# A change to a kernel

A Trainium2 kernel in raw Bass. Each change is traced through the code before it is run; then its result is given, and at the end why.

## The inputs

The reference program's inputs, by name, type and shape:

~~~text
x: float32 [6250, 128]
src: int32 [200000]
dst: int32 [200000]
edge_weight: float32 [200000]
L0_gnn_weight: float32 [3, 128, 128]
L0_gnn_w_ih: float32 [384, 128]
L0_gnn_w_hh: float32 [384, 128]
L0_gnn_b_ih: float32 [384]
L0_gnn_b_hh: float32 [384]
L1_gnn_W0: float32 [128, 128]
L1_gnn_b0: float32 [128]
L1_gnn_W1: float32 [128, 128]
L1_gnn_b1: float32 [128]
L1_gnn_W2: float32 [128, 128]
L1_gnn_b2: float32 [128]
~~~

## The kernel

This version passes the check below. Parts that the changes do not touch are left out, as marked.

~~~python
from contextlib import ExitStack
import concourse.bass as bass
from concourse import mybir
F32 = mybir.dt.float32
I32 = mybir.dt.int32
I16 = mybir.dt.int16
F16 = mybir.dt.float16
BF16 = mybir.dt.bfloat16
ALU = mybir.AluOpType
ACT = mybir.ActivationFunctionType
P = 128
N_NODES = 6250
N_EDGES = 200000
N_LAYERS = 3
# ... lines 15 to 22 left out
TILES = -(-N_NODES // P)
NODES = TILES * P
FULL = N_NODES // P
TAIL = N_NODES - FULL * P
GROUPS = 14
GW = NODES // GROUPS
SUB = GW // 4
PARTS = GW // SUB
STRIPS = NODES // SUB
WIDE = TILES + 1
ROW = TILES * SUB
SIZE = STRIPS * P * ROW
SLAB_TILES = [(0, 13), (13, 25), (25, 37), (37, 49)]
# ... lines 36 to 45 stand in the diff
WIN = 2
SLOTS = P
SHARE = SLOTS // WIN
OWN = SHARE - 1
LANES = 112
GATHERS = NODES // WIN // LANES
# ... lines 52 to 55 left out
LEAPS = -(-N_EDGES // LEAP)
LAST_LEAP = (N_EDGES - REACH) // LEAP
assert LAST_LEAP * LEAP + REACH == N_EDGES and REACH >= LEAP + SHARE
AHEAD_SPANS = 4
BATCH = 8
BUFS = 2
# ... lines 62 to 65 left out
SPAN = WIN * LANES
STRIP_BATCHES = SUB // WIN // BATCH
STRIPS_PER_GATHER = SPAN // SUB
BATCHES = STRIPS_PER_GATHER * STRIP_BATCHES
GATES_AT = 1
FIRST_BATCH = 1
PAIRS = GROUPS // 2
# ... lines 73 to 79 stand in the diff
CHUNKS = [(c, min(CHUNK, TILES - c)) for c in range(0, TILES, CHUNK)]
# ... lines 81 to 86 stand in the diff
    with ctx:
        def sb(name, shape, dt=F32):
            return ctx.enter_context(nc.sbuf_tensor(name, shape, dt))
        def sem(name):
            return ctx.enter_context(nc.semaphore(name))
        adj_w = nc.dram_tensor("adj_w", [SIZE + P], F32).ap()
# ... lines 93 to 99 stand in the diff
            return adj[0:SIZE].rearrange("(u p e) -> p u e", p=P, e=ROW)
        xT = sb("xT", [P, NODES])
        shared = sb("shared", [P, NODES + 6 * GW])
        resT = shared[:, 0:NODES]
        def gate_buffer(i):
            return shared[:, NODES + i * GW:NODES + (i + 1) * GW]
        Y = sb("Y", [P, TILES, P])
        ring_flat = sb("ring", [P, (WIN * STRIPS_PER_GATHER + 1) * ROW])[:, :]
        ident = sb("ident", [P, P])
        aggS = [gate_buffer(0), gate_buffer(1)]
# ... lines 110 to 138 left out
        bases = sb("bases", [LANES, WIN, GATHERS + AHEAD_SPANS])
        firsts_s = sb("firsts_s", [LANES, LEAPS], I16)
        counted = late[0:LANES, 0:LEAPS // 2].bitcast(BF16)
# ... lines 142 to 179 left out
        ps = ctx.enter_context(nc.psum_tensor("ps", [P, 8, 512], F32))
# ... lines 181 to 190 left out
        s_slab = [sem(f"s_slab{s}") for s in range(SLABS)]
        s_used = sem("s_used")
# ... lines 193 to 201 left out
        s_ye1 = sem("s_ye1")
# ... lines 203 to 207 left out
        s_evac = sem("s_evac")
        s_gate = sem("s_gate")
# ... lines 210 to 267 left out
        s_list = [sem(f"s_list{i}") for i in range(RUN_SPANS)]
        s_mask = sem("s_mask")
        s_rows = sem("s_rows")
        s_row = [sem(f"s_row{b}") for b in range(ROW_BUFS)]
        s_acc = sem("s_acc")
        s_flipr = sem("s_flipr")
# ... lines 274 to 292 left out
        OWN_TILES = 4
# ... lines 294 to 301 left out
        START = 1
        FREE = 2
        SC = 8
        SC_FIRST = 11
        STAT = 2 * PT + 2
        STAT1_AT = [0, 8, 18]
        STAT1 = 18
# ... lines 309 to 314 stand in the diff
            return per_first + NC * (l - 1) if l else 0
        strip_w = ring_flat[:, 0:2 * STRIPS_PER_GATHER * ROW].rearrange("p (r b h c) -> p r b h c", r=2, h=TILES, c=SUB)
        strip_h = ring_flat[:, 2 * STRIPS_PER_GATHER * ROW:(2 * STRIPS_PER_GATHER + 1) * ROW].bitcast(F16)\
            .rearrange("p (b h c) -> p b h c", h=TILES, c=SUB)
        ring = ring_flat[:, 0:SLABS * PARTS * SH * SUB].rearrange("p (s u h c) -> p s u h c", s=SLABS, u=PARTS, h=SH)
        ring_h = ring_flat[:, 0:HALVES * PARTS * HH * SUB].bitcast(F16)\
# ... lines 321 to 325 left out
        starts_at = [sum(widths[:i]) for i in range(len(widths) + 1)]
        assert starts_at[-1] <= NODES
        transposed, columns, stages, edges_now, hot_lo, hot, near = (shared[:, starts_at[i]:starts_at[i + 1]] for i in range(7))
        transposed = transposed.rearrange("p (k w) -> p k w", k=ROWS)
        columns = columns.bitcast(BF16).rearrange("p (b k w t) -> p b k w t", b=2, k=2 + WPARTS, t=2)
        edges_now = edges_now[0:LANES, :].rearrange("p (b e k) -> p b e k", b=2, k=3)
# ... lines 332 to 347 stand in the diff
            v = columns[:, par, kind, k * BATCH:(k + 1) * BATCH, :].rearrange("p w (o t) -> p w o t", o=1)
            return v.to_broadcast([P, BATCH, width // 2, 2])
        def every_window(iota, width):
            return iota[:, :].rearrange("p (o x t) -> p o x t", o=1, t=2).to_broadcast([P, BATCH, width // 2, 2])
        def stage(i, dt=F32):
            v = stages[0:LANES, i * SLOTS:(i + 1) * SLOTS]
# ... lines 354 to 363 left out
        AGG_BANK, COLUMN_BANK, RZ_BANK, IH_BANK = 4, 5, 6, 7
        agg_span = aggS[0][:, 0:SPAN]
        def natural(v):
            return v.rearrange("p (q d j) -> p q j d", d=WIN, j=UNIT)
        def in_units(v):
            return v.rearrange("p (q j d) -> p q d j", d=WIN, j=UNIT)
        def by_unit(v):
            return v.rearrange("p (q j d) -> p q j d", d=WIN, j=UNIT)
# ... lines 372 to 382 left out
        def _(sp):
# ... lines 384 to 386 left out
            sp.dma_start(Y[:, 0:FULL, :], x[0:FULL * P, :].rearrange("(t p) f -> p t f", p=P)).then_inc(s_in, 16)
            sp.dma_start(Y[0:TAIL, FULL, :], x[FULL * P:N_NODES, :]).then_inc(s_in, 16)
            sp.dma_start(gru_raw[:, 0:3, :], w_ih.rearrange("(c p) f -> p c f", p=P)).then_inc(s_in, 16)
            sp.dma_start(gru_raw[:, 3:6, :], w_hh.rearrange("(c p) f -> p c f", p=P)).then_inc(s_in, 16)
            for k, w in enumerate((W0, W1, W2)):
                sp.dma_start(w_raw[:, k, :], w).then_inc(s_in, 16)
# ... lines 393 to 407 stand in the diff
                             res_tile(PT * i, PT).rearrange("p (t f) -> p t f", f=P)).then_inc(s_out, 16)
            with sp.Fori(0, GATHERS // 2) as i:
                for par in range(2):
                    for b in range(STRIPS_PER_GATHER):
                        u = 2 * STRIPS_PER_GATHER * i + STRIPS_PER_GATHER * par + b
# ... lines 413 to 415 left out
                        sp.dma_start(strip_rows(adj_w)[bass.ds(u, 1), :, :].rearrange("o p e -> (o p) e"),
                                     strip_w[:, 1 - par, b, :, :].rearrange("p h c -> p (h c)"))\
                          .then_inc(s_sw[STRIPS_PER_GATHER * par + b], 16)
# ... lines 419 to 426 left out
            for buf in range(2):
                sp.wait_ge(s_near[buf], 16 * ((GATHERS + 4 - buf) // 2))
            sp.wait_ge(s_colv, COL_STEPS * (GATHERS + 1))
            sp.wait_ge(s_keep, 16)
            sp.wait_ge(s_fagg, GATHERS)
# ... lines 432 to 440 stand in the diff
                    sp.dma_start(ring_h[:, r, s, :, 0:h1 - h0, :].rearrange("p u h c -> p u (h c)"),
                                 strips(adj_h)[:, bass.ds(2 * PARTS * i + PARTS * r, PARTS), h0 * SUB:h1 * SUB])\
                      .then_inc(s_slab_h[HALVES * r + s], 16)
                for r in range(2):
                    for s in range(HALVES):
                        sp.wait_ge(s_used, SLABS * (N_LAYERS - 1) * DENSE + HALVES * r + s + 1)
# ... lines 447 to 501 left out
        def _(pool):
# ... lines 503 to 603 left out
            def prepare_spans(i):
                for par in range(2):
# ... lines 606 to 611 left out
                    if isinstance(t, int) and 0 <= t + 2 - (GATHERS - RUN_SPANS) < RUN_SPANS:
                        run = t + 2 - (GATHERS - RUN_SPANS)
                        pool.tensor_scalar(run_take[:, run:run + 1], take_now[:, 0:1], float(N_EDGES - RUN), None, ALU.min)\
                            .then_inc(s_start, 1)
                        pool.wait_ge(s_start, run + 1)
                    for d, k in enumerate(FETCH_AT):
                        pool.wait_ge(s_bmm, UNITS * (BUFS + BATCHES * t + k))
                        pool.sem_inc(s_mark_pool, 1)
                        gather(par, d)
                    make_columns(t + 1, 1 - par)
                    near_rows(t + 3, 1 - par)
                    pool.wait_ge(s_bmm, UNITS * (BUFS + BATCHES * t + NEAR_AT))
                    pool.sem_inc(s_mark_pool, 1)
                    gather_near(1 - par)
            with pool.Fori(0, GATHERS // 2 - 2) as i:
                prepare_spans(i)
            for i in range(GATHERS // 2 - 2, GATHERS // 2):
                prepare_spans(i)
            pool.wait_ge(s_steps, WIN * (GATHERS + 2))
# ... lines 631 to 649 stand in the diff
            with pool.If(fits):
                for b in range(STRIPS_PER_GATHER):
                    pool.wait_ge(s_sh[b], 16 * (1 + GATHERS))
                for run in range(RUN_SPANS):
                    pool.indirect_dma_start(out=run_edges[:, run, :, :].bitcast(I32).rearrange("p e k -> p (e k)"),
# ... lines 655 to 662 stand in the diff
                pool.wait_ge(s_zero, 16 * 2 * STRIPS)
                with pool.Fori(0, BLOCKS) as b:
                    pool.wait_ge(s_bv, START + BV * (b + 1))
                    pool.sem_inc(s_mark_pool, 1)
                    for adj, val, s in ((adj_w, w_sum, s_scw), (adj_c, count, s_scc)):
                        pool.indirect_dma_start(out=adj.rearrange("(e o) -> e o", o=1),
                                                out_offset=bass.IndirectOffsetOnAxis(ap=cell[:, 0:1], axis=0),
                                                in_=val[:, :], in_offset=None, compute_op=ALU.add).then_inc(s, 16)
# ... lines 671 to 674 left out
        def _(pe):
            pe.sem_inc(s_used, SLABS)
            pe.sem_inc(s_used_h, 2 * HALVES)
            pe.sem_inc(s_evac, FREE)
            pe.sem_inc(s_act, FREE)
            pe.sem_inc(s_gate, FREE)
# ... lines 681 to 688 left out
            def node_major(layer, w):
                for j, (c, n) in enumerate(CHUNKS):
                    pe.wait_ge(s_ye, START + NC * layer + max(j - 1, 0))
                    for k in range(n):
                        mm = pe.matmul(ps[:, 6 + j % 2, k * P:(k + 1) * P], xT[:, tile_cols(c + k)], w,
# ... lines 694 to 697 left out
            def node_chunks(layer, lo, hi, banks):
                for j in range(lo, hi):
                    c, n = CHUNKS[j]
                    users = [i for i in range(j) if banks[i] == banks[j]]
                    if users:
                        pe.wait_ge(s_ye, START + NC * (layer - 1) + users[-1] + 1)
                    if layer == 1:
                        pe.wait_ge(s_fgv, START + GV * min(((c + n) * P - 1) // SPAN + 1, GATHERS))
                    else:
                        pe.wait_ge(s_gv, START + GV * (((c + n) * P - 1) // GW + 1))
                    for k in range(n):
                        mm = pe.matmul(ps[:, banks[j], k * P:(k + 1) * P], xT[:, tile_cols(c + k)], gw[:, layer, :],
                                       start=True, stop=True)
                    mm.then_inc(s_yp, 1)
            def aggregate(n, bank, last=True, slabs=range(SLABS), chunks_of=None, chunks_in_bank=0,
                          skipped=0):
                pe.wait_ge(s_evac, n + 1)
                for s in slabs:
                    h0, h1 = SLAB_TILES[s]
                    pe.wait_ge(s_slab[s], 16 * (n - skipped + 1))
                    for h in range(h0, h1):
                        if chunks_of is not None and (h % CHUNK == 0 or h == h0):
                            pe.wait_ge(s_ye, START + NC * (chunks_of - 1) + max(h // CHUNK + 1, chunks_in_bank))
                        mm = pe.matmul(ps[:, bank, 0:GW], Y[:, h, :], ring[:, s, :, h - h0, :],
                                       start=(h == 0), stop=(last and h == TILES - 1))
                    mm.then_inc(s_used, 1)
            def gates(n, par, g):
                xg = xT[:, bass.ds(g * GW, GW)]
                pe.wait_ge(s_evac, FREE + n + 1)
                pe.wait_ge(s_rz, START + 2 * n)
                pe.wait_ge(s_gv, START + GV * (n - 1) + 2 if isinstance(n, int) else START + GV * n)
                for bank, c in ((2, 0), (3, 1)):
                    pe.matmul(ps[:, bank, 0:GW], wT[:, c, :], aggS[par], start=True, stop=False)
                    pe.matmul(ps[:, bank, 0:GW], wT[:, 3 + c, :], xg, start=False, stop=True)
                pe.matmul(ps[:, 4, 0:GW], wT[:, 2, :], aggS[par], start=True, stop=True)
                pe.matmul(ps[:, 5, 0:GW], wT[:, 5, :], xg, start=True, stop=True).then_inc(s_gate, 1)
# ... lines 734 to 748 left out
            def layer_norm(which):
# ... lines 750 to 757 left out
                for g in range(GROUPS):
                    pe.wait_ge(s_sq, which * GROUPS + g + 1)
                    mm = pe.matmul(ps[:, 2, 0:GW], row_averager[:, GROUPS - 1 - g:GROUPS - 1 - g + P], group(y_flat, g),
                                   start=(g == 0), stop=(g == GROUPS - 1))
                mm.then_inc(s_var, 1)
                pe.wait_ge(s_rec, which + 1)
                for g in range(GROUPS):
                    if g >= 4:
# ... lines 766 to 796 stand in the diff
                          chunks_in_bank=max(j + 1 for j in range(first + 1) if THIRD_BANKS[j] == 0))
                node_chunks(2, first + 1, NC, THIRD_BANKS)
                aggregate(n0, 0, slabs=range(2, SLABS), chunks_of=2, skipped=1)
                for i in range(PAIRS - 1):
                    aggregate(n0 + 2 * i + 1, 1, skipped=1)
                    if i == 0:
                        pe.wait_ge(s_sc, 2)
                        pe.matmul(ps[:, 6, 0:1], w_abs[:, :], x_top[:, :], start=True, stop=True).then_inc(s_bnd, 1)
# ... lines 805 to 818 stand in the diff
            def flip_sums(p, banks):
                pe.wait_ge(s_sum0, 2 * (p + 1))
                if p == 0:
# ... lines 822 to 826 left out
                else:
                    pe.wait_ge(s_ye1, START + 4 * PT)
                for bank, (k0, k1) in zip(banks, PAIR_CHUNKS):
                    for k in range(k0, k1):
                        mm = pe.transpose(ps[:, bank, (k - k0) * P:(k - k0 + 1) * P], xT[:, tile_cols(PT * p + k)],
                                          ident[:, :])
                mm.then_inc(s_flip0, 1)
            def first_messages(lo, hi):
                for c in range(lo, hi):
                    p, part = divmod(c, 2)
                    k0, k1 = PAIR_CHUNKS[part]
                    bank = Y_BANKS[c]
                    before = [b for b in range(c) if Y_BANKS[b] == bank]
                    if before:
                        q, earlier_part = divmod(before[-1], 2)
                        pe.wait_ge(s_ye1, START + PT * q + PAIR_CHUNKS[earlier_part][1])
                    elif bank == 1:
                        pe.wait_ge(s_evac, FREE + 2 * GROUPS)
                    elif bank >= 6:
                        pe.wait_ge(s_norm0, START + PT * (PAIRS - 2))
                    elif bank in (2, 3):
                        pe.wait_ge(s_rz, START + 2 * 2 * GROUPS)
                    elif bank in (4, 5):
                        pe.wait_ge(s_norm0, START + PT * (PAIRS - 1))
                    for k in range(k0, k1):
                        mm = pe.matmul(ps[:, bank, (k - k0) * P:(k - k0 + 1) * P], xT[:, tile_cols(PT * p + k)], wcur[:, :],
                                       start=True, stop=True)
                    mm.then_inc(s_yp1, 1)
            def messages(l):
                pe.wait_ge(s_norm0, START + TILES)
                for j, (c, n) in enumerate(CHUNKS):
                    if j >= 6:
                        pe.wait_ge(s_ye1, START + y_base(l, TILES) + j - 5)
                    pe.wait_ge(s_act, FREE + (l - 1) * GROUPS + ((c + n) * P - 1) // GW + 1)
                    for k in range(n):
                        mm = pe.matmul(ps[:, 2 + j % 6, k * P:(k + 1) * P], xT[:, tile_cols(c + k)],
                                       wT[:, 2 * N_LAYERS + l, :], start=True, stop=True)
                    mm.then_inc(s_yp1, 1)
# ... lines 865 to 868 left out
            def halves_of_group(l, i, par, parts, fresh=False):
                for s in parts:
                    h0, h1 = HALF_TILES[s]
                    pe.wait_ge(s_slab_h[HALVES * par + s], 16 * (PAIRS * l + i + 1))
                    for h in range(h0, h1):
                        if fresh and l == 0:
# ... lines 875 to 881 stand in the diff
                            mm = pe.matmul(ps[:, par, 0:GW], part[:, h, :], ring_h[:, par, s, :, h - h0, :],
                                           start=(h == 0 and part is Y_high), stop=(h == TILES - 1 and part is Y_low))
                    mm.then_inc(s_used_h, 1)
# ... lines 885 to 887 left out
            def flip_out(p, c):
                pe.wait_ge(s_act, FREE + (N_LAYERS - 1) * GROUPS + (2 * p + 1 if p == PAIRS - 1 and c == 0 else 2 * p + 2))
# ... lines 890 to 892 left out
                for k in range(k0, k1):
                    mm = pe.transpose(ps[:, 4 + c, (k - k0) * P:(k - k0 + 1) * P], xT[:, tile_cols(PT * p + k)], ident[:, :])
                mm.then_inc(s_flip1, 1)
# ... lines 896 to 927 left out
            def slots_to_partitions(t):
                pe.wait_ge(s_own, OWN_STEPS * (t + 1))
                for kind, v in enumerate((key_now, lo_now, weights_now)):
                    mm = pe.transpose(ps[:, COLUMN_BANK, kind * LANES:(kind + 1) * LANES], stage(v),
# ... lines 932 to 1031 left out
            with pe.Else():
# ... lines 1033 to 1050 left out
                for j, (c, n) in enumerate(CHUNKS):
                    pe.wait_ge(s_norm, GROUPS + -(-(c + n) * P // GW))
                    if j >= 4:
                        pe.wait_ge(s_outa, j - 3)
                    for k in range(n):
                        mm = pe.transpose(ps[:, 4 + j % 4, k * P:(k + 1) * P], xT[:, tile_cols(c + k)], ident[:, :])
                    mm.then_inc(s_outp, 1)
        @block.scalar
        def _(act):
# ... lines 1060 to 1063 left out
            for k, b in enumerate((b0, b1, b2)):
                act.dma_start(bg[:, k:k + 1], b.rearrange("(p o) -> p o", o=1)).then_inc(s_in, 16)
            act.wait_ge(s_const, N_CONST)
            act.activation(warm[:, :], eps_t[:, :], ACT.Sigmoid).then_inc(s_warm, 1)
            def evac(n, par, skipped=0):
                act.wait_ge(s_used, SLABS * (n - skipped + 2))
# ... lines 1070 to 1082 stand in the diff
                act.activation(r_t, ps[:, 2, 0:GW], ACT.Sigmoid, bias=brz[:, 0:1]).then_inc(s_rz, 1)
                act.activation(z_t, ps[:, 3, 0:GW], ACT.Sigmoid, bias=brz[:, 1:2]).then_inc(s_rz, 1)
            def tanh(n):
                act.wait_ge(s_gv, START + GV * n + 2)
                act.activation(n_t, t_t, ACT.Tanh).then_inc(s_n, 1)
            def update(n):
                sigmoids(n)
                tanh(n)
            def take_chunks(layer, lo, hi, banks):
                for j in range(lo, hi):
                    c, n = CHUNKS[j]
                    act.wait_ge(s_yp, NC * (layer - 1) + j + 1)
                    act.activation(Y[:, c:c + n, :], ps[:, banks[j], 0:n * P].rearrange("p (c f) -> p c f", f=P), ACT.Copy)\
                       .then_inc(s_ye, 1)
# ... lines 1097 to 1109 left out
            def layer_norm(which):
# ... lines 1111 to 1114 left out
                act.activation(y_flat[:, 0:GW], ps[:, 2, 0:GW], ACT.Sqrt, bias=eps_t[:, 0:1]).then_inc(s_std, 1)
            def deviate(p):
                act.wait_ge(s_stat0, STAT * p + 2 * PT)
                act.activation(deviations[:, :], moments[:, :, 1:2].rearrange("p k o -> p (k o)"), ACT.Sqrt,
                               bias=eps_t[:, 0:1]).then_inc(s_std0, 1)
            def keep_norm(p, banks):
                act.wait_ge(s_stat0, STAT * (p + 1))
                for bank, (k0, k1) in zip(banks, PAIR_CHUNKS):
                    for k in range(k0, k1):
                        act.activation(res_tile(PT * p + k), ps[:, bank, (k - k0) * P:(k - k0 + 1) * P], ACT.Identity,
                                       bias=shifts[:, k:k + 1], scale=scales[:, bass.ds(PT * p + k, 1)]).then_inc(s_norm0, 1)
            def first_highs(lo, hi):
                for c in range(lo, hi):
                    p, part = divmod(c, 2)
                    act.wait_ge(s_yp1, c + 1)
                    act.wait_ge(s_stat0, STAT * (p + 1))
                    k0, k1 = PAIR_CHUNKS[part]
                    for k in range(k0, k1):
                        t = PT * p + k
                        act.activation(Y_high[:, t, :], ps[:, Y_BANKS[c], (k - k0) * P:(k - k0 + 1) * P], ACT.Copy,
                                       scale=scales[:, t:t + 1]).then_inc(s_yh, 1)
            def second_gru_layer():
                take_chunks(1, 0, 3, SECOND_BANKS)
                fused_sigmoids(GATHERS - 1)
                take_chunks(1, 3, 4, SECOND_BANKS)
                fused_tanh(GATHERS - 1)
# ... lines 1141 to 1159 stand in the diff
                take_chunks(2, first + 1, NC, THIRD_BANKS)
                keep_rows(1)
                evac(n0, 0, 1)
                evac(n0 + 1, 1, 1)
# ... lines 1164 to 1170 stand in the diff
                    keep_norm(i - 1, (6, 7))
# ... lines 1172 to 1182 stand in the diff
                first_highs(5, 10)
                deviate(PAIRS - 2)
                first_highs(10, 12)
                keep_norm(PAIRS - 2, (4, 5))
                deviate(PAIRS - 1)
                first_highs(12, 14)
# ... lines 1189 to 1330 left out
        def _(dve):
# ... lines 1332 to 1337 left out
            def mix(n):
                dve.wait_ge(s_gate, FREE + n + 1)
                dve.wait_ge(s_n, START + n)
                dve.wait_ge(s_rz, START + 2 * n + 1)
                dve.scalar_tensor_tensor(out=t_t, in0=ps[:, 5, 0:GW], scalar=bhh[:, 2:3], in1=r_t,
                                         op0=ALU.add, op1=ALU.mult).then_inc(s_gv, 1)
                dve.wait_ge(s_gv, START + GV * n + 1)
                dve.scalar_tensor_tensor(out=t_t, in0=ps[:, 4, 0:GW], scalar=bih[:, 2:3], in1=t_t,
                                         op0=ALU.add, op1=ALU.add).then_inc(s_gv, 1)
            def blend(n, g):
# ... lines 1348 to 1352 left out
                dve.tensor_tensor(xg, xg, z_t, ALU.mult).then_inc(s_gv, 1)
                dve.wait_ge(s_gv, START + GV * n + 4)
                dve.tensor_tensor(xg, xg, n_t, ALU.add).then_inc(s_gv, 1)
# ... lines 1356 to 1358 left out
            def weigh_runs():
                for run in range(RUN_SPANS):
                    dve.wait_ge(s_list[run], 16)
                    for d in range(WIN):
                        t = GATHERS - RUN_SPANS + run
# ... lines 1364 to 1379 stand in the diff
                            dve.wait_ge(s_acc, done + d + 1 - WIN)
                            add = dve.scalar_tensor_tensor(out=run_sums[:, run, d, :], in0=run_rows[:, buf, :], scalar=weight,
                                                           in1=run_sums[:, run, d, :], op0=ALU.mult, op1=ALU.add)
                        else:
                            add = dve.tensor_scalar(run_sums[:, run, d, :], run_rows[:, buf, :], weight, None, ALU.mult)
                        add.then_inc(s_acc, 1)
            def gru_layers(first, layers):
# ... lines 1387 to 1390 left out
                dve.wait_ge(s_gv, START + GV * layers * GROUPS)
            def layer_norm(which):
                with dve.Fori(0, GROUPS) as g:
                    dve.tensor_tensor(group(xT, g), group(xT, g), group(resT, g), ALU.add).then_inc(s_sum, 1)
# ... lines 1395 to 1401 left out
                dve.reciprocal(y_flat[:, 0:GW], y_flat[:, 0:GW]).then_inc(s_rec, 1)
                for g in range(GROUPS):
                    dve.wait_ge(s_spread, which * GROUPS + g + 1)
                    dve.tensor_tensor(group(xT, g), group(xT, g), ps[:, g % 4, 0:GW], ALU.mult).then_inc(s_norm, 1)
# ... lines 1406 to 1449 left out
            def blend_and_sum(n, g):
                blend(n, g)
                dve.wait_ge(s_gv, START + GV * (n + 1))
                dve.tensor_tensor(group(xT, g), group(xT, g), group(resT, g), ALU.add).then_inc(s_sum0, 1)
            def first_lows(lo, hi):
                for c in range(lo, hi):
                    p, part = divmod(c, 2)
                    k0, k1 = PAIR_CHUNKS[part]
                    dve.wait_ge(s_yh, PT * p + k1)
                    for k in range(k0, k1):
                        t = PT * p + k
                        dve.scalar_tensor_tensor(out=Y_low[:, t, :], in0=ps[:, Y_BANKS[c], (k - k0) * P:(k - k0 + 1) * P],
                                                 scalar=scales[:, t:t + 1], in1=Y_high[:, t, :], op0=ALU.mult,
                                                 op1=ALU.subtract).then_inc(s_ye1, 1)
            def last_gru_layer():
# ... lines 1465 to 1474 left out
                for i in range(1, PAIRS - 1):
                    statistics(i - 1, (6, 7))
# ... lines 1477 to 1486 stand in the diff
                first_lows(5, 10)
                statistics(PAIRS - 2, (4, 5))
                first_lows(10, 12)
                statistics(PAIRS - 1, (6, 7))
                first_lows(12, 14)
            def finish(p, c):
                k0, k1 = OUT_CHUNKS[c]
                n, t0, done = k1 - k0, PT * p + k0, STAT1 * p + STAT1_AT[c]
# ... lines 1495 to 1497 left out
                dve.tensor_tensor(res_tile(t0, n), res_tile(t0, n), ps[:, 4 + c, 0:n * P], ALU.add).then_inc(s_add1, 1)
# ... lines 1499 to 1502 left out
                dve.wait_ge(s_stat1, done + n)
# ... lines 1504 to 1508 left out
                dve.wait_ge(s_stat1, done + 2 * n + 1)
                dve.scalar_tensor_tensor(out=shifts[:, k0:k1], in0=moments[:, k0:k1, 0:1].rearrange("p k o -> p (k o)"),
                                         scalar=-1.0, in1=scales[:, k0:k1], op0=ALU.mult, op1=ALU.mult).then_inc(s_stat1, 1)
# ... lines 1512 to 1600 left out
            def hot_span(t, par, use, n_gates):
                dve.wait_ge(s_colv, COL_STEPS * (t + 1))
                for k in range(BATCHES):
# ... lines 1604 to 1615 left out
                    buf = k % BUFS
# ... lines 1617 to 1630 left out
            dve.tensor_scalar(own_tile[:, :, :], own_i[:, :, :], 7, None, ALU.logical_shift_right).then_inc(s_key, 1)
            dve.tensor_scalar(own_row[:, :, :], own_i[:, :, :], P - 1, None, ALU.bitwise_and).then_inc(s_key, 1)
            dve.wait_ge(s_key, 2)
            dve.tensor_scalar(own_key[:, :, real], own_tile[:, :, :], float(-FOREIGN), None, ALU.add).then_inc(s_key, 1)
# ... lines 1635 to 1643 left out
            dve.tensor_tensor(brz[:, :], bih[:, 0:2], bhh[:, 0:2], ALU.add).then_inc(s_brz, 1)
# ... lines 1645 to 1649 left out
            for run in range(RUN_SPANS):
                dve.wait_ge(s_run[run], 16)
                for d in range(WIN):
                    t, made = GATHERS - RUN_SPANS + run, WIN * run + d
# ... lines 1654 to 1660 stand in the diff
                              run_found, ALU.min).then_inc(s_runs, 1)
            dve.wait_ge(s_runs, WIN * RUN_SPANS + 1)
            dve.tensor_reduce(covered[:, :], found[:, :, real],
                              mybir.AxisListType.XY, ALU.add).then_inc(s_found, 1)
            dve.wait_ge(s_cov, 1)
            dve.tensor_scalar(flag[:, :], ps[0:1, COLUMN_BANK, 0:1], float(N_EDGES), None, ALU.is_equal).then_inc(s_flag, 1)
# ... lines 1667 to 1681 left out
            with dve.Else():
# ... lines 1683 to 1687 left out
                with dve.Fori(0, BLOCKS) as b:
# ... lines 1689 to 1691 left out
                    done = [0]
# ... lines 1693 to 1764 left out
~~~

## The check

Each version is built for the chip and then run in the instruction-level simulator with its race detector on. The run must end, and the outputs must be finite and agree with the reference within bounds. A version can fail by a data race, a semaphore race, a deadlock, NaN or inf, wrong values, a read of memory that it has not written, or a refusal by the build. The simulator fills memory that was never written with NaN and refuses most reads of bytes that still belong to an earlier tile.

## Change 1, to the kernel above

~~~diff
--- before.py
+++ after.py
@@ -36,10 +36,9 @@
 SLABS = len(SLAB_TILES)
 SH = 13
 RUN = 100
-RUN_SPANS = 2
+RUN_SPANS = 3
 ROW_BUFS = 8
 ROUNDS = RUN_SPANS * RUN
-assert ROUNDS % ROW_BUFS == 0
 HALF_TILES = [(0, 25), (25, 49)]
 HALVES = len(HALF_TILES)
 HH = 25
@@ -73,7 +72,7 @@
 PT = TILES // PAIRS
 PAIR_CHUNKS = [(0, 4), (4, PT)]
 OUT_CHUNKS = [(0, 3), (3, PT)]
-Y_BANKS = [0, 1, 6, 7, 0, 1, 6, 7, 2, 3, 2, 3, 4, 5]
+Y_BANKS = [0, 6, 7, 1, 0, 6, 7, 1, 2, 3, 2, 3, 4, 5]
 EB = 125
 BLOCKS = N_EDGES // EB
 CHUNK = 4
@@ -81,6 +80,7 @@
 NC = len(CHUNKS)
 SECOND_BANKS = [1, 2, 3, 5] * 3 + [1]
 THIRD_BANKS = [6, 7, 0] * 3 + [6, 7, 6, 7]
+EARLY_CHUNKS = 2
 def gnn_program(nc, x, src, dst, firsts, nodes, edges, edge_weight, gnn_w, w_ih, w_hh, b_ih, b_hh,
                 W0, b0, W1, b1, W2, b2, out):
     ctx = ExitStack()
@@ -93,7 +93,7 @@
         adj_c = nc.dram_tensor("adj_c", [SIZE + P], F32).ap()
         adj_h = nc.dram_tensor("adj_h", [SIZE], F16).ap()
         x_keep = nc.dram_tensor("x_keep", [P, NODES], F32).ap()
-        y_rows = nc.dram_tensor("y_rows", [NODES, P], F32).ap()
+        y_rows = nc.dram_tensor("y_rows", [P * TILES, P], F32).ap()
         def strip_rows(adj):
             return adj[0:SIZE].rearrange("(u p e) -> u p e", p=P, e=ROW)
         def strips(adj):
@@ -309,6 +309,7 @@
         LAST_ACT = 5
         DENSE = GROUPS - 1
         RUN_SLOTS = GROUPS - 3
+        MASK_STEPS = WIN + 3
         def sc_base(l):
             return SC_FIRST + SC * (l - 1) if l else 0
         def y_base(l, per_first):
@@ -332,16 +333,19 @@
         near = near[0:LANES, :].bitcast(I16).rearrange("p (b e) -> p b e", b=2)
         hot_lo = hot_lo.bitcast(BF16).rearrange("p (b w x) -> p b w x", b=BUFS, w=BATCH)
         hot = hot.bitcast(BF16).rearrange("p (b w k x) -> p b w k x", b=BUFS, w=BATCH, k=KINDS)
-        run_sizes = [ROW_BUFS * P, RUN_SPANS * WIN * P, RUN_SPANS * RUN * 3, RUN_SPANS * WIN * RUN]
-        run_at = [SLABS * PARTS * SH * SUB + sum(run_sizes[:i]) for i in range(5)]
+        run_sizes = [ROW_BUFS * P, RUN_SPANS * WIN * P, RUN_SPANS * RUN * 3, RUN_SPANS * WIN * RUN, RUN_SPANS * RUN]
+        run_at = [SLABS * PARTS * SH * SUB + sum(run_sizes[:i]) for i in range(6)]
         assert run_at[-1] <= (WIN * STRIPS_PER_GATHER + 1) * ROW
-        run_rows, run_sums, run_edges, run_weights = (ring_flat[0:LANES, run_at[i]:run_at[i + 1]] for i in range(4))
+        run_rows, run_sums, run_edges, run_weights, run_index = (ring_flat[0:LANES, run_at[i]:run_at[i + 1]] for i in range(5))
         run_rows = run_rows.rearrange("p (b f) -> p b f", f=P)
         run_sums = run_sums.rearrange("p (s d f) -> p s d f", s=RUN_SPANS, d=WIN)
         run_edges = run_edges.rearrange("p (s e k) -> p s e k", s=RUN_SPANS, k=3)
         run_weights = run_weights.rearrange("p (s d e) -> p s d e", s=RUN_SPANS, d=WIN)
+        run_index = run_index.bitcast(I32).rearrange("p (s e) -> p s e", s=RUN_SPANS)
         run_take = own_tile[:, 0, 0:RUN_SPANS]
         run_found = own_row[:, :, 0:RUN_SPANS].bitcast(F32)
+        def run_nodes(run):
+            return near[:, run % 2, run // 2 * RUN:(run // 2 + 1) * RUN]
         def in_pairs(v):
             return v.rearrange("p w (x t) -> p w x t", t=2)
         def values(par, kind, k, width):
@@ -393,15 +397,29 @@
             sp.dma_start(gw[:, :, :], gnn_w.rearrange("l i o -> i l o")).then_inc(s_in, 16)
             sp.wait_ge(s_xt, NC)
             sp.dma_start(x_keep, xT[:, :]).then_inc(s_keep, 16)
-            def layer_streams(adj, first, layers, groups=GROUPS):
+            def layer_streams(adj, first, layers):
                 with sp.Fori(0, layers) as l:
-                    with sp.Fori(0, groups) as g:
-                        n = (first + l) * groups + g
+                    with sp.Fori(0, GROUPS) as g:
+                        n = (first + l) * GROUPS + g
                         for s, (h0, h1) in enumerate(SLAB_TILES):
                             sp.wait_ge(s_used, SLABS * n + s + 1)
                             sp.dma_start(ring[:, s, :, 0:h1 - h0, :].rearrange("p u h c -> p u (h c)"),
                                          strips(adj)[:, bass.ds(PARTS * g, PARTS), h0 * SUB:h1 * SUB])\
                               .then_inc(s_slab[s], 16)
+            def dense_streams(layer):
+                n0 = layer * DENSE
+                with sp.Fori(0, DENSE - 1) as g:
+                    for s, (h0, h1) in enumerate(SLAB_TILES):
+                        sp.wait_ge(s_used, SLABS * (n0 + g) + s + 1)
+                        sp.dma_start(ring[:, s, :, 0:h1 - h0, :].rearrange("p u h c -> p u (h c)"),
+                                     strips(adj_w)[:, bass.ds(PARTS * g, PARTS), h0 * SUB:h1 * SUB])\
+                          .then_inc(s_slab[s], 16)
+                g = DENSE - 1
+                for s, (h0, h1) in enumerate(SLAB_TILES):
+                    sp.wait_ge(s_used, SLABS * (n0 + g) + s + 1)
+                    sp.dma_start(ring[:, s, 0:STRIPS_PER_GATHER, 0:h1 - h0, :].rearrange("p u h c -> p u (h c)"),
+                                 strips(adj_w)[:, PARTS * g:PARTS * g + STRIPS_PER_GATHER, h0 * SUB:h1 * SUB])\
+                      .then_inc(s_slab[s], 16)
             def store_pair(i):
                 sp.wait_ge(s_norm1, START + PT * (i + 1))
                 sp.dma_start(out[PT * i * P:PT * (i + 1) * P, :].rearrange("(t p) f -> p t f", p=P),
@@ -432,9 +450,9 @@
             sp.wait_ge(s_flag, 1)
             fits = sp.value_load(flag[0:1, 0:1], min_val=0, max_val=1)
             with sp.If(fits):
-                layer_streams(adj_w, 0, 1, DENSE)
+                dense_streams(0)
                 sp.dma_start(resT, x_keep).then_inc(s_kept, 16)
-                layer_streams(adj_w, 1, N_LAYERS - 2, DENSE)
+                dense_streams(1)
                 def stream_counts(l, i, r, s):
                     h0, h1 = HALF_TILES[s]
                     sp.wait_ge(s_used_h, HALVES * (GROUPS * l + 2 * i + r) + s + 1)
@@ -631,19 +649,20 @@
             for buf in range(2):
                 pool.wait_ge(s_near[buf], 16 * ((GATHERS + 4 - buf) // 2))
             for run in range(RUN_SPANS):
-                pool.indirect_dma_start(out=near[:, run, 0:RUN], out_offset=None, in_=nodes.rearrange("(e o) -> e o", o=1),
+                pool.indirect_dma_start(out=run_nodes(run), out_offset=None, in_=nodes.rearrange("(e o) -> e o", o=1),
                                         in_offset=bass.IndirectOffsetOnAxis(ap=run_take[:, run:run + 1], axis=0))\
                     .then_inc(s_run[run], 16)
             def fetch_rows(layer):
                 pool.wait_ge(s_rows, 16 * (layer + 1))
                 for i in range(ROUNDS):
                     run, r = divmod(i, RUN)
-                    made = ROUNDS * layer + i - ROW_BUFS
-                    if made >= 0:
-                        pool.wait_ge(s_acc, WIN * (made + 1))
+                    if i >= ROW_BUFS:
+                        pool.wait_ge(s_acc, WIN * (ROUNDS * layer + i - ROW_BUFS + 1))
+                    elif layer:
+                        pool.wait_ge(s_acc, WIN * ROUNDS * layer)
                     pool.indirect_dma_start(out=run_rows[:, i % ROW_BUFS, :], out_offset=None, in_=y_rows,
                                             in_offset=bass.IndirectOffsetOnAxis(
-                                                ap=run_edges[:, run, r, 0:1].bitcast(I32), axis=0))\
+                                                ap=run_index[:, run, r:r + 1], axis=0))\
                         .then_inc(s_row[i % ROW_BUFS], 16)
             pool.wait_ge(s_flag, 1)
             fits = pool.value_load(flag[0:1, 0:1], min_val=0, max_val=1)
@@ -655,8 +674,7 @@
                                             out_offset=None, in_=edges,
                                             in_offset=bass.IndirectOffsetOnAxis(ap=run_take[:, run:run + 1], axis=0))\
                         .then_inc(s_list[run], 16)
-                for run in range(RUN_SPANS):
-                    pool.wait_ge(s_list[run], 16)
+                pool.wait_ge(s_mask, MASK_STEPS * RUN_SPANS)
                 for layer in range(N_LAYERS - 1):
                     fetch_rows(layer)
             with pool.Else():
@@ -766,31 +784,45 @@
                         pe.wait_ge(s_norm, which * GROUPS + g - 3)
                     pe.matmul(ps[:, g % 4, 0:GW], ident[:, g:g + 1].to_broadcast([P, P]), y_flat[:, 0:GW],
                               start=True, stop=True).then_inc(s_spread, 1)
-            def flip_runs(layer):
-                pe.wait_ge(s_acc, WIN * ROUNDS * (layer + 1))
-                pe.wait_ge(s_evac, GROUPS * (layer + 1))
-                for run in range(RUN_SPANS):
+            def flip_runs(layer, runs, bank, c):
+                pe.wait_ge(s_acc, WIN * (ROUNDS * layer + RUN * runs.stop))
+                for run in runs:
                     for d in range(WIN):
-                        c = (WIN * run + d) * LANES
-                        mm = pe.transpose(ps[:, 1, c:c + LANES], run_sums[:, run, d, :], ident[0:LANES, 0:LANES])
+                        mm = pe.transpose(ps[:, bank, c:c + LANES], run_sums[:, run, d, :], ident[0:LANES, 0:LANES])
+                        c += LANES
                 mm.then_inc(s_flipr, 1)
+            def aggregate_half(n, layer):
+                pe.wait_ge(s_evac, n + 1)
+                for s, (h0, h1) in enumerate(SLAB_TILES):
+                    pe.wait_ge(s_slab[s], 16 * (n - layer + 1))
+                    for h in range(h0, h1):
+                        mm = pe.matmul(ps[:, 0, 0:SPAN], Y[:, h, :], ring[:, s, 0:STRIPS_PER_GATHER, h - h0, :],
+                                       start=(h == 0), stop=(h == TILES - 1))
+                    mm.then_inc(s_used, 1)
+                flip_runs(layer, range(0, 1), 0, SPAN)
             def second_gru_layer():
                 node_chunks(1, 0, 3, SECOND_BANKS)
                 fused_gates(GATHERS - 1)
                 node_chunks(1, 3, NC, SECOND_BANKS)
                 aggregate(0, 0, chunks_of=1)
-                with pe.Fori(0, PAIRS - 1) as i:
+                with pe.Fori(0, PAIRS - 2) as i:
                     aggregate(2 * i + 1, 1)
                     gates(2 * i, 0, 2 * i)
                     aggregate(2 * i + 2, 0)
                     gates(2 * i + 1, 1, 2 * i + 1)
-                flip_runs(0)
+                aggregate(GROUPS - 3, 1)
+                gates(GROUPS - 4, 0, GROUPS - 4)
+                aggregate_half(GROUPS - 2, 0)
+                gates(GROUPS - 3, 1, GROUPS - 3)
+                pe.wait_ge(s_evac, GROUPS)
+                flip_runs(0, range(1, RUN_SPANS), 1, 0)
+                node_chunks(2, 0, EARLY_CHUNKS, THIRD_BANKS)
                 gates(GROUPS - 2, 0, GROUPS - 2)
             def last_gru_layer():
                 n0 = GROUPS
                 done = [j for j, (c, n) in enumerate(CHUNKS) if (c + n) * P <= (GROUPS - 2) * GW]
                 first = len(done)
-                node_chunks(2, 0, first, THIRD_BANKS)
+                node_chunks(2, EARLY_CHUNKS, first, THIRD_BANKS)
                 gates(GROUPS - 1, 1, GROUPS - 1)
                 node_chunks(2, first, first + 1, THIRD_BANKS)
                 aggregate(n0, 0, slabs=range(2), chunks_of=2, skipped=1,
@@ -805,14 +837,19 @@
                     else:
                         flip_sums(i - 1, (6, 7))
                     gates(n0 + 2 * i, 0, 2 * i)
-                    aggregate(n0 + 2 * i + 2, 0, skipped=1)
+                    if i < PAIRS - 2:
+                        aggregate(n0 + 2 * i + 2, 0, skipped=1)
+                    else:
+                        aggregate_half(n0 + GROUPS - 2, 1)
                     if i == 0:
                         pe.wait_ge(s_sc, 9)
                         pe.transpose(ps[:, 7, 0:P], w_row[:, :], ident[:, :]).then_inc(s_bnd, 1)
                     gates(n0 + 2 * i + 1, 1, 2 * i + 1)
-                flip_runs(1)
+                pe.wait_ge(s_evac, 2 * GROUPS)
+                flip_runs(1, range(1, RUN_SPANS), 1, 0)
+                first_messages(0, 2)
                 gates(n0 + GROUPS - 2, 0, GROUPS - 2)
-                first_messages(0, 4)
+                first_messages(2, 4)
                 gates(n0 + GROUPS - 1, 1, GROUPS - 1)
                 first_messages(4, 10)
                 flip_sums(PAIRS - 2, (4, 5))
@@ -875,7 +912,7 @@
                             p, k = divmod(h, PT)
                             for c0, c1 in PAIR_CHUNKS:
                                 if k == c0 or h == h0 and c0 < k < c1:
-                                    pe.wait_ge(s_ye1, START + max(PT * p + c1, 2 * PT + PAIR_CHUNKS[par][1]))
+                                    pe.wait_ge(s_ye1, START + max(PT * p + c1, 4 * PT if par else 2 * PT + 4))
                         elif fresh and h % CHUNK == 0:
                             pe.wait_ge(s_ye1, START + y_base(l, TILES) + h // CHUNK + 1)
                         for part in (Y_high, Y_low):
@@ -1070,13 +1107,19 @@
                 act.wait_ge(s_gate, n + 1)
                 act.activation(by_unit(aggS[par]), natural(ps[:, par, 0:GW]), ACT.Copy).then_inc(s_evac, 1)
             def evac_runs(layer, n):
-                act.wait_ge(s_flipr, layer + 1)
+                act.wait_ge(s_flipr, 2 * layer + 2)
                 act.wait_ge(s_gate, n + 1)
-                act.activation(aggS[1].rearrange("p (s w d) -> p s d w", s=RUN_SPANS, d=WIN),
-                               ps[:, 1, 0:GW].rearrange("p (s d w) -> p s d w", s=RUN_SPANS, d=WIN), ACT.Copy).then_inc(s_evac, 1)
+                act.activation(aggS[1].rearrange("p (s w d) -> p s d w", s=2, d=WIN),
+                               ps[:, 1, 0:GW].rearrange("p (s d w) -> p s d w", s=2, d=WIN), ACT.Copy).then_inc(s_evac, 1)
+            def evac_half(layer, n):
+                act.wait_ge(s_flipr, 2 * layer + 1)
+                act.wait_ge(s_gate, n + 1)
+                act.activation(by_unit(aggS[0][:, 0:SPAN]), natural(ps[:, 0, 0:SPAN]), ACT.Copy)
+                act.activation(aggS[0][:, SPAN:GW].rearrange("p (w d) -> p d w", d=WIN),
+                               ps[:, 0, SPAN:GW].rearrange("p (d w) -> p d w", d=WIN), ACT.Copy).then_inc(s_evac, 1)
             def keep_rows(layer):
                 act.wait_ge(s_ye, START + NC * (layer + 1))
-                act.dma_start(y_rows.rearrange("(t p) f -> p t f", p=P), Y[:, :, :]).then_inc(s_rows, 16)
+                act.dma_start(y_rows.rearrange("(p t) f -> p t f", t=TILES), Y[:, :, :]).then_inc(s_rows, 16)
             def sigmoids(n):
                 act.wait_ge(s_gate, FREE + n + 1)
                 act.wait_ge(s_gv, START + GV * n)
@@ -1141,19 +1184,25 @@
                 take_chunks(1, 4, NC, SECOND_BANKS)
                 keep_rows(0)
                 evac(0, 0)
-                with act.Fori(0, PAIRS - 1) as i:
+                with act.Fori(0, PAIRS - 2) as i:
                     evac(2 * i + 1, 1)
                     update(2 * i)
                     evac(2 * i + 2, 0)
                     update(2 * i + 1)
+                evac(GROUPS - 3, 1)
+                update(GROUPS - 4)
+                evac_half(0, GROUPS - 2)
+                sigmoids(GROUPS - 3)
+                tanh(GROUPS - 3)
                 evac_runs(0, GROUPS - 1)
+                take_chunks(2, 0, EARLY_CHUNKS, THIRD_BANKS)
                 sigmoids(GROUPS - 2)
-                take_chunks(2, 0, 2, THIRD_BANKS)
+                take_chunks(2, EARLY_CHUNKS, 4, THIRD_BANKS)
                 tanh(GROUPS - 2)
             def last_gru_layer():
                 n0 = GROUPS
                 first = len([j for j, (c, n) in enumerate(CHUNKS) if (c + n) * P <= (GROUPS - 2) * GW])
-                take_chunks(2, 2, first, THIRD_BANKS)
+                take_chunks(2, 4, first, THIRD_BANKS)
                 sigmoids(GROUPS - 1)
                 take_chunks(2, first, first + 1, THIRD_BANKS)
                 tanh(GROUPS - 1)
@@ -1164,7 +1213,7 @@
                 update(n0)
                 evac(n0 + 2, 0, 1)
                 update(n0 + 1)
-                with act.Fori(1, PAIRS - 1) as i:
+                with act.Fori(1, PAIRS - 2) as i:
                     n = n0 + 2 * i
                     evac(n + 1, 1, 1)
                     deviate(i - 1)
@@ -1172,11 +1221,18 @@
                     update(n)
                     evac(n + 2, 0, 1)
                     update(n + 1)
+                evac(n0 + GROUPS - 3, 1, 1)
+                deviate(PAIRS - 3)
+                keep_norm(PAIRS - 3, (6, 7))
+                update(n0 + GROUPS - 4)
+                evac_half(1, n0 + GROUPS - 2)
+                update(n0 + GROUPS - 3)
                 evac_runs(1, n0 + GROUPS - 1)
+                first_highs(0, 1)
                 sigmoids(n0 + GROUPS - 2)
-                first_highs(0, 1)
+                first_highs(1, 2)
                 tanh(n0 + GROUPS - 2)
-                first_highs(1, 4)
+                first_highs(2, 4)
                 sigmoids(n0 + GROUPS - 1)
                 first_highs(4, 5)
                 tanh(n0 + GROUPS - 1)
@@ -1364,16 +1420,24 @@
                         dve.scalar_tensor_tensor(out=run_weights[:, run, d, :], in0=run_edges[:, run, :, 2].bitcast(I32),
                                                  scalar=bases[:, d, t:t + 1], in1=run_edges[:, run, :, 1],
                                                  op0=ALU.is_equal, op1=ALU.mult).then_inc(s_mask, 1)
-                dve.wait_ge(s_mask, RUN_SPANS * WIN)
+                    sources = run_edges[:, run, :, 0].bitcast(I32)
+                    done = MASK_STEPS * run + WIN
+                    dve.tensor_scalar(run_index[:, run, :], sources, P - 1, None, ALU.bitwise_and).then_inc(s_mask, 1)
+                    dve.wait_ge(s_mask, done + 1)
+                    dve.tensor_scalar(sources, sources, 7, None, ALU.logical_shift_right).then_inc(s_mask, 1)
+                    dve.wait_ge(s_mask, done + 2)
+                    dve.scalar_tensor_tensor(out=run_index[:, run, :], in0=run_index[:, run, :], scalar=float(TILES), in1=sources,
+                                             op0=ALU.mult, op1=ALU.add).then_inc(s_mask, 1)
+                dve.wait_ge(s_mask, MASK_STEPS * RUN_SPANS)
             def add_rows(layer, slot):
                 if slot >= RUN_SLOTS:
                     return
                 for i in range(ROUNDS * slot // RUN_SLOTS, ROUNDS * (slot + 1) // RUN_SLOTS):
                     run, r = divmod(i, RUN)
                     buf, done = i % ROW_BUFS, WIN * (ROUNDS * layer + i)
-                    dve.wait_ge(s_row[buf], 16 * ((ROUNDS * layer + i) // ROW_BUFS + 1))
+                    dve.wait_ge(s_row[buf], 16 * (len(range(buf, ROUNDS, ROW_BUFS)) * layer + i // ROW_BUFS + 1))
                     if r == 0 and layer:
-                        dve.wait_ge(s_flipr, layer)
+                        dve.wait_ge(s_flipr, 2 * layer)
                     for d in range(WIN):
                         weight = run_weights[:, run, d, r:r + 1]
                         if r:
@@ -1477,10 +1541,11 @@
                     for par in range(2):
                         sum_group(n0 + 2 * i + par, 2 * i + par)
                         add_rows(1, 2 * i + par)
+                first_lows(0, 1)
                 mix(n0 + GROUPS - 2)
-                first_lows(0, 1)
+                first_lows(1, 2)
                 blend_and_sum(n0 + GROUPS - 2, GROUPS - 2)
-                first_lows(1, 4)
+                first_lows(2, 4)
                 mix(n0 + GROUPS - 1)
                 first_lows(4, 5)
                 blend_and_sum(n0 + GROUPS - 1, GROUPS - 1)
@@ -1654,7 +1719,7 @@
                     dve.wait_ge(s_steps, WIN * (GATHERS + 2))
                     if made:
                         dve.wait_ge(s_runs, made)
-                    dve.tensor_scalar(counted[:, 0:RUN], near[:, run, 0:RUN], bases[:, d, t:t + 1], 0.0, ALU.is_equal, ALU.add,
+                    dve.tensor_scalar(counted[:, 0:RUN], run_nodes(run), bases[:, d, t:t + 1], 0.0, ALU.is_equal, ALU.add,
                                       accum_out=run_found[:, d, run:run + 1]).then_inc(s_runs, 1)
             dve.wait_ge(s_runs, WIN * RUN_SPANS)
             dve.tensor_tensor(found[:, :, GATHERS - RUN_SPANS:GATHERS], found[:, :, GATHERS - RUN_SPANS:GATHERS],
~~~

### Trace

1. The hunks in order:
   - Constants: RUN_SPANS goes 2→3, so ROUNDS goes 200→300; the ROUNDS % ROW_BUFS assert is dropped.
   - Y_BANKS is reordered, EARLY_CHUNKS = 2 is new, `y_rows` becomes [P * TILES, P], and MASK_STEPS = 5 is new.
   - `run_sizes` gains `run_index`; `run_nodes` is new and slices `near`.
   - SP: `dense_streams` replaces two `layer_streams` calls (s_used, s_slab, ring).
   - Pool: node fetch into `run_nodes`, `fetch_rows` waits, a wait on s_mask in place of s_list.
   - PE: `flip_runs` is split and `aggregate_half` is new (banks 0 and 1, s_flipr, s_used); `node_chunks` and `first_messages` move; the s_ye1 bound in `halves_of_group` changes.
   - Scalar: `evac_runs`, `evac_half`, `keep_rows` layout, reordered chunks and highs.
   - Vector: `weigh_runs` adds three index ops per run; `add_rows` waits; reordered lows; counting reads `run_nodes`.

2. Sizes: NODES = 49·128 = 6272, GW = 448, SUB = 112, GATHERS = 6272/2/112 = 28, SPAN = 224, STRIPS_PER_GATHER = 2, ROW = 5488. Does the run area still fit in the ring? The base is 4·4·13·112 = 23296. The sizes are 8·128 = 1024, 3·2·128 = 768, 3·100·3 = 900, 3·2·100 = 600 and 3·100 = 300, in all 3592. The end is 26888 against 5·5488 = 27440, so the assert holds.

3. `run_nodes`: run 0 is near[:,0,0:100], run 1 is near[:,1,0:100], run 2 is near[:,0,100:200]. The three do not overlap. The width of `near` per buffer is on a line left out, so whether 200 fits cannot be settled from the print.

4. RUN_SPANS is also read in code that the diff does not touch. Among the users printed are `run_take = own_tile[:, 0, 0:RUN_SPANS]`, the s_list and s_run loops, the `found` slice, and this in `prepare_spans`:
   `if isinstance(t, int) and 0 <= t + 2 - (GATHERS - RUN_SPANS) < RUN_SPANS:`
   `run = t + 2 - (GATHERS - RUN_SPANS)`
   `pool.tensor_scalar(run_take[:, run:run + 1], ...).then_inc(s_start, 1)`
   `pool.wait_ge(s_start, run + 1)`.
   Which t are ints? The definition of t lies in lines 606 to 611, but its range follows from what is printed. `near_rows(t + 3, 1 - par)` and `make_columns(t + 1, 1 - par)` give t the parity of par. The final waits of 16·((28+4−buf)//2) count 16 fetches into near buffer 0 and 15 into buffer 1, 31 in all. That fits indices 0 to 30, so the last t is 27 and t = 2i + par.

5. The static part is `for i in range(GATHERS // 2 - 2, GATHERS // 2)`, i = 12 and 13, hence t = 24, 25, 26, 27. The part before it is `with pool.Fori(0, GATHERS // 2 - 2) as i`, t = 0 to 23, where i is a runtime loop value and t is not a Python int. Neither bound is in the diff.
   Old constants: GATHERS − RUN_SPANS = 26. t = 24 gives run 0 (increment to 1, wait for 1), t = 25 gives run 1 (increment to 2, wait for 2), t = 26 gives 2 and is excluded. This agrees exactly with the loop split.
   New constants: GATHERS − RUN_SPANS = 25. Run 0 needs t = 23, the last trip (i = 11, par = 1) of the Fori, where `isinstance(t, int)` is false. Nothing is emitted for run 0. t = 24 gives run 1, t = 25 gives run 2, and t = 26 gives 3 and is excluded.

6. Can the s_start wait still be met? At t = 24 the first `tensor_scalar` raises s_start from 0 to 1. The next Pool line is `pool.wait_ge(s_start, 2)`. The next increment, for run 2 at t = 25, is behind that wait on the same queue. Could another increment exist in the lines left out? Old run 0 waited for 1 directly after its own increment and old run 1 for 2, a numbering that counts these increments and nothing else; no printed line elsewhere increments s_start. So Pool stops at t = 24 with s_start at 1.

7. What depends on Pool after that? The gathers for `FETCH_AT`, `make_columns(t + 1)` and `near_rows(t + 3)` for t ≥ 24 follow the wait. PE and Vector need columns for spans 25 to 27, and SP waits for `s_colv, COL_STEPS * (GATHERS + 1)`. Pool itself never reaches the `run_nodes` gathers, so `dve.wait_ge(s_run[run], 16)` is unmet. s_flag is consequently not raised and neither branch starts. If the count were met some other way, run_take[:, 0:1] would index the fetch with bytes of `own_tile` meant for something else, which is a second fault.

8. The remaining places, briefly. `fetch_rows` with 300 rounds: buffers 0 to 3 take 38 rows per layer and buffers 4 to 7 take 37. The expression `len(range(buf, ROUNDS, ROW_BUFS)) * layer + i // ROW_BUFS + 1` matches: for layer 1, i = 4, it is 37 + 1 = 38. On a new layer the first eight fetches wait for s_acc at WIN·ROUNDS·layer, which frees every buffer.

9. Index layout: `keep_rows` writes node t·128 + p to row p·49 + t. `run_index` is (n & 127)·49 + (n >> 7), at most 6271, below 2^24, so the fp32 arithmetic noted in the Trainium skill on VectorE is exact. The in-place shift of `sources` waits for done + 1 and the multiply waits for done + 2. Each run adds 2 + 3 = 5 to s_mask, in agreement with MASK_STEPS.

10. s_flipr and s_used: `flip_runs` runs twice per layer, raising s_flipr to 1 and 2 in layer 0 and to 3 and 4 in layer 1; `evac_half` waits for 1 and 3, `evac_runs` for 2 and 4, `add_rows` for 2. `aggregate_half` increments s_used once per slab, four in all, as `aggregate` does, and `dense_streams` supplies the thirteenth group with two strips. In bank 0 the matmuls fill columns 0 to 223 and the transposes 224 to 447 after the sum has closed, all on PE, so the cleared bits do no harm. These counts close.

11. Weighing: the dense phase looks carefully counted but comes after the flag. The earliest and schedule-independent fault is in the unchanged `prepare_spans`: with RUN_SPANS = 3, run 0 falls in the dynamic loop, and Pool waits for s_start ≥ 2 when it can be only 1. The width of `near` stays an open, lesser risk of a build refusal. The forecast is a hang on Pool.

Verdict before the run: it deadlocks (chance of passing: 6 in 100).

### Result

The version deadlocked.

~~~text
DeadlockException: Deadlock detected!
simulate(): machine quiescent with 7 timeline(s) still parked — deadlock:
  Core 0: PL waits for an instruction of its own.
  The program has branches, so an instruction said to be still to come may never run.
  Core 0: PL is stuck at I-1106 (EventSemaphore, just before kernel.py:580): s_start (Sem196) is 1 and must be >= 2. PL I-1162 (TensorScalarPtr, kernel.py:632) would add 1, but comes 36 instructions after this wait, on the same engine.
  Core 0: PE is stuck at I-19119 (FusedRegOps, just before kernel.py:983): s_hot (Sem185) is 1750 and must be >= 1755. DVE I-13923 (TensorTensor, kernel.py:1683) adds 1 on each pass of its loop, and DVE is stuck in that loop at I-19378; 139 more instructions would add to it.
  Core 0: SP is stuck at I-19063 (FusedRegOps, just before kernel.py:432): s_bev (Sem188) is 1404 and must be >= 1432. ACT I-12134 (Activation, kernel.py:1335) adds 1 on each pass of its loop, and ACT is stuck in that loop at I-12360; 111 more instructions would add to it.
  Core 0: DVE is stuck at I-19378 (FusedRegOps, just before kernel.py:1683): s_colv (Sem184) is 150 and must be >= 156. PL I-1117 (TensorCopy, kernel.py:596) would add 1, but comes 7 instructions after I-1106, where PL is stuck; 23 more instructions would add to it.
  Core 0: ACT is stuck at I-12360 (Activation, kernel.py:1335): s_bmm (Sem187) is 704 and must be >= 705. PE I-5496 (Matmult, kernel.py:983) adds 1 on each pass of its loop, and PE is stuck in that loop at I-19119; 27 more instructions would add to it.
~~~

## Trying a fix

Steps 5 and 6 found it. PL is parked with s_start at 1, needing 2, as computed there for t = 24. A repair must make t = 23 a Python int, so the split between `pool.Fori` and the unrolled range has to follow RUN_SPANS.

~~~diff
--- before.py
+++ after.py
@@ -642,7 +642,7 @@
                     pool.sem_inc(s_mark_pool, 1)
                     gather_near(1 - par)
-            with pool.Fori(0, GATHERS // 2 - 2) as i:
+            with pool.Fori(0, (GATHERS - RUN_SPANS - 2) // 2) as i:
                 prepare_spans(i)
-            for i in range(GATHERS // 2 - 2, GATHERS // 2):
+            for i in range((GATHERS - RUN_SPANS - 2) // 2, GATHERS // 2):
                 prepare_spans(i)
             pool.wait_ge(s_steps, WIN * (GATHERS + 2))
~~~

The split becomes (28 - 3 - 2) // 2 = 11, so t = 22 to 27 are unrolled and runs 0, 1 and 2 are emitted at t = 23, 24 and 25, raising s_start in the order waited for. Every span is still prepared once. The branch after the flag has not yet run: the first activation of `evac_half`, which raises no semaphore, is an open risk. A pass is more likely than not. Chance of passing: 72 in 100.

The patched version failed with a data race.

~~~text
PsumBankConflict: PSUM bank conflict (core 0): PE WRITE(ps) and the earlier Activation READ(ps) both use PSUM bank 0, partitions 0-31, and nothing orders them: the earlier instruction is Activation instruction #1920 and engine PE is only synchronized with Activation instructions through #1918. Two engines may not access one 2048-byte PSUM bank within the same 32-partition quadrant at the same time, reads included and whether or not their bytes overlap (here partitions 0-127 on Activation and 0-127 on PE): the bank is one single-ported RAM per partition and the hardware does not arbitrate. On trn2 the NEFF runs to completion and NRT reports TRAINIUM_NC_ERROR_TYPE_PSUM_COLLISION (NRT_EXEC_COMPLETED_WITH_ERR, code 1004), a colliding read can return corrupted data and a colliding Activation or DVE write is mostly dropped; measured for every pairing of a PE write, an Activation read or write and a DVE read or write in one block, clean across quadrants and across banks. Order the two with a semaphore wait, or put them on different banks. (neuron-cc's scheduler fences such pairs, in a pass 
~~~

### A second try, on top of the first

The first fault is gone; one that it hid now shows. The message, which is cut, says that PE writes bank 0 while ordered only after Activation #1918, yet #1920 read that bank. The likely pair is `first_messages(0, 2)` and the second activation of `evac_half(1, n0 + GROUPS - 2)`. s_evac starts at FREE = 2, so evacuation 26 raises it to 29, but PE waits only for 2 * GROUPS = 28, which is evacuation 25. Chunk 0 lies in bank 0, for which `first_messages` has no wait. The change moved it ahead of `gates(n0 + GROUPS - 2, ...)`, whose wait for 29 had covered it. PE must wait for FREE + 2 * GROUPS - 1 before writing bank 0. A branch in `first_messages` delays only that bank, and leaves `flip_runs` on bank 1 alone.

~~~diff
--- before.py
+++ after.py
@@ -878,4 +878,6 @@
                         q, earlier_part = divmod(before[-1], 2)
                         pe.wait_ge(s_ye1, START + PT * q + PAIR_CHUNKS[earlier_part][1])
+                    elif bank == 0:
+                        pe.wait_ge(s_evac, FREE + 2 * GROUPS - 1)
                     elif bank == 1:
                         pe.wait_ge(s_evac, FREE + 2 * GROUPS)
~~~

Evacuation 26 needs s_flipr at 3 and s_gate at 27, both supplied by PE before this point, so the wait for 29 can be met and orders both reads of `evac_half` before the write. Bank 6, for chunk 1, already waits on s_norm0, and bank 1 waits for 30. Remaining risks are the left-out code that prepares `wcur` and the later phases, which had not run when the check stopped. A pass is likely. Chance of passing: 82 in 100.

The patched version passed the check.

The run confirms both patches together; the version was not run on a chip. The new wait cures the race: 29 is the count that `evac_half` for n = 26 brings, and no more order is asked of bank 0. The second try says that the branch delays only that bank; it is taken only for bank 0, but PE takes its queue in order, so the work behind the wait, on any bank, is held too. `first_messages(0, 2)` keeps its new place ahead of the gates, and all three runs stay. What is given up is one trip of the dynamic loop, now unrolled. The pass bears out the pair that the second try called likely.

## Why change 1 failed

The rule comes from the code and the message: an in-order queue that waits for a count which only its own later increment can bring never moves. In the earlier kernel the runs fell on t = 24 and 25, both in the static part, so each numbered wait followed its own increment. A chip would hang too (not run).

The second rule is that of the Trainium skill's page on PSUM: two engines may not be in one bank and quadrant at once, so this PE write must be ordered after the Scalar engine's last read of that bank and quadrant, by a wait of its own or by one earlier in PE's queue. Before the change the order of the calls supplied it, since `first_messages(0, 4)` came after `gates(n0 + GROUPS - 2, 0, GROUPS - 2)`.

The trace in hindsight. The forecast of a deadlock was right, and steps 5 and 6 decided it. Step 4 inferred t = 2i + par from printed lines, since the definition of t is left out, and step 6 inferred that nothing else raises s_start; the message settles the latter and fits the former. Step 7's second fault, a run 0 whose `run_take` is never written, is absent from the patched version. The width of `near` did not stop the build.

Step 10 left a gap: it counted s_flipr and s_used and looked at bank 0 only among PE's own writes. It did not ask what orders `first_messages(0, 2)` after the Scalar engine's read of bank 0.

To carry over. When a constant that sets how many final iterations need compile-time handling grows, recompute which iterations are Python ints and which run in the dynamic loop, then replay the numbered semaphore waits from the first one emitted. When a call moves ahead of another, list the waits that it inherited from that other call, and supply again each one that its own reads and writes need and that no earlier wait still covers.
